# A change to a kernel

A Trainium2 kernel in Tile. Each change is traced through the code before it is run; then its result is given, and at the end why.

## The inputs

From the reference program:

~~~python
kernel_name = 'mk_xattn_ffn_d4_seqx_r8_a8e6a6'
~~~

The reference program's inputs, by name, type and shape:

~~~text
x: float32 [4, 512, 128]
ctx_1024: float32 [4, 77, 128]
mask_1xSxS2_ff0: float32 [1, 512, 77]
mask_BxSxS2_bk0: bool [4, 512, 77]
L0_xattn_fm_w: float32 [8, 8]
L0_xattn_fm_b: float32 [8]
L0_xattn_fc_w: float32 [128, 256]
L0_xattn_fc_b: float32 [128]
L0_ffn_Wg: float32 [128, 8]
L0_ffn_Ws1: float32 [128, 256]
L0_ffn_Ws3: float32 [128, 256]
L0_ffn_Ws2: float32 [256, 128]
L0_ffn_We1: float32 [8, 128, 256]
L0_ffn_We3: float32 [8, 128, 256]
L0_ffn_We2: float32 [8, 256, 128]
L1_xattn_Wq: float32 [128, 128]
L1_xattn_bq: float32 [128]
L1_xattn_Wk: float32 [128, 128]
L1_xattn_bk: float32 [128]
L1_xattn_Wv: float32 [128, 128]
L1_xattn_bv: float32 [128]
L1_xattn_Wo: float32 [128, 128]
L1_xattn_bo: float32 [128]
L1_ffn_gate_w: float32 [8, 128]
L1_ffn_gate_b: float32 [8]
L1_ffn_w1: float32 [8, 128, 512]
L1_ffn_b1: float32 [8, 512]
L1_ffn_w2: float32 [8, 512, 128]
L1_ffn_b2: float32 [8, 128]
L2_xattn_kernel_q: float32 [1, 1, 128, 128]
L2_xattn_kernel_k: float32 [1, 1, 128, 128]
L2_xattn_kernel_v: float32 [1, 1, 128, 128]
L2_xattn_bias_q: float32 [128]
L2_xattn_bias_k: float32 [128]
L2_xattn_bias_v: float32 [128]
L2_ffn_W1: float32 [512, 128]
L2_ffn_b1: float32 [512]
L2_ffn_W2: float32 [128, 512]
L2_ffn_b2: float32 [128]
L2_ffn_scale: float32 []
L3_xattn_Wq: float32 [128, 128]
L3_xattn_Wkv: float32 [128, 256]
L3_xattn_Wproj: float32 [128, 128]
L3_xattn_bproj: float32 [128]
L3_ffn_ln1_g: float32 [128]
L3_ffn_ln1_b: float32 [128]
L3_ffn_ln2_g: float32 [128]
L3_ffn_ln2_b: float32 [128]
L3_ffn_wq: float32 [128, 128]
L3_ffn_bq: float32 [128]
L3_ffn_wk: float32 [128, 128]
L3_ffn_bk: float32 [128]
L3_ffn_wv: float32 [128, 128]
L3_ffn_bv: float32 [128]
L3_ffn_wo: float32 [128, 128]
L3_ffn_bo: float32 [128]
L3_ffn_gate_w: float32 [128, 8]
L3_ffn_gate_b: float32 [8]
L3_ffn_w1: float32 [8, 128, 512]
L3_ffn_b1: float32 [8, 512]
L3_ffn_w2: float32 [8, 512, 128]
L3_ffn_b2: float32 [8, 128]
~~~

## The kernel

This version passes the check below. Parts that the changes do not touch are left out, as marked.

~~~python
import math
from contextlib import ExitStack
import concourse.bass as bass
import concourse.tile as tile
from concourse import mybir
from concourse._compat import with_exitstack
F32 = mybir.dt.float32
BF16 = mybir.dt.bfloat16
U8 = mybir.dt.uint8
I32 = mybir.dt.int32
AF = mybir.ActivationFunctionType
ALU = mybir.AluOpType
AX = mybir.AxisListType
B, S, D, NK, H = 4, 512, 128, 77, 16
NK1 = NK + 1
NT = S // 128
NG = 4
E = 8
CAP = max(1, math.ceil(1.25 * (B * S / E)))
EPS = 1e-5
TS = 256
# ... lines 22 to 24 left out
def _layout(names):
    at, offs = 0, {}
# ... lines 27 to 30 left out
PACKS = {
    "pc": [("m4", 4), ("m2", 2), ("t77", 6), ("t78", 6)],
    "pi": [("i77", 4 * NK), ("i78", 4 * NK1), ("i128", 512), ("sel", 4 * NK1), ("id", 128)],
    "p0": [("ident", 128), ("upper", 128), ("shift", 32), ("rev", 8), ("bd", 256), ("fc", 256),
           ("sgn", 1), ("fb", 1)],
    "p1": [("wg", 8), ("ws1", 256), ("ws3", 256), ("ws2", 256)],
    "p2": [("wq", 128), ("wk", 128), ("wv", 128), ("wo", 128), ("qb", 1), ("kb", 1)],
    "p3": [("wg", 8), ("w1", 4096), ("w2", 4096), ("b1", 32), ("b2", 8)],
    "p4": [("wq", 128), ("wk", 128), ("wv", 128), ("bq", 1), ("bk", 1), ("mask", 512)],
    "p5": [("w1", 512), ("w2", 512), ("b1", 4), ("scale", 1)],
    "p6": [("wq", 128), ("wk", 128), ("wv", 128), ("wo", 128)],
# ... lines 42 to 52 stand in the diff
def tile_kernel(ctx: ExitStack, tc: tile.TileContext, ins, out):
    nc = tc.nc
    wp = ctx.enter_context(tc.tile_pool(name="weights", bufs=1))
    res = ctx.enter_context(tc.tile_pool(name="residual", bufs=1))
    base = ctx.enter_context(tc.tile_pool(name="base", bufs=2))
    small = ctx.enter_context(tc.tile_pool(name="small", bufs=4))
    psc = ctx.enter_context(tc.tile_pool(name="psc", bufs=2, space=bass.MemoryType.PSUM))
    pmm = ctx.enter_context(tc.tile_pool(name="pmm", bufs=1, space=bass.MemoryType.PSUM))
    def load_pack(name, pool, tag):
        w = pool.tile([128, LAYOUTS[name][1]], F32, tag=tag, name=name)
        nc.sync.dma_start(out=w, in_=ins[name])
        offs = LAYOUTS[name][0]
        return lambda n: w[:, offs[n][0] : offs[n][1]]
    ctx_tok = wp.tile([NK, B, D], F32, tag="ctx_tok", name="ctx_tok")
    nc.sync.dma_start(out=ctx_tok, in_=ins["ctx"].rearrange("b k d -> k b d"))
    p0 = load_pack("p0", wp, "p0")
    cst = load_pack("pc", wp, "pc")
    xs = []
    for b in range(B):
        xb = res.tile([128, NT, D], F32, tag=f"x{b}", name=f"x{b}")
        nc.scalar.dma_start(out=xb, in_=ins["x"][b].rearrange("(i p) d -> p i d", p=128))
# ... lines 74 to 79 stand in the diff
    pr = load_pack("pr", wp, "pr")
    p4 = load_pack("p4", wp, "p4")
    p5 = load_pack("p5", wp, "p5")
    p6 = load_pack("p6", wp, "p6")
    p7 = load_pack("p7", wp, "p7")
    def row(n):
        return rows_t[0:1, ROW_LAYOUT[0][n][0] : ROW_LAYOUT[0][n][1]]
    ident = p0("ident")
    rev = p0("rev")
    ones = wp.tile([128, 128], F32, tag="ones", name="ones")
# ... lines 90 to 93 left out
    with tc.tile_pool(name="tmp", bufs=1) as tp:
# ... lines 95 to 104 left out
    onesb = wp.tile([128, 128], BF16, tag="onesb", name="onesb")
    nc.vector.memset(onesb, 1.0)
    route = ctx.enter_context(tc.tile_pool(name="route", bufs=1))
# ... lines 108 to 127 left out
    keep = early.enter_context(tc.tile_pool(name="keep", bufs=1))
    p3 = load_pack("p3", keep, "p3")
    m3s = []
    for i in range(2):
        m = wp.tile([128, NT, 128], BF16, tag=f"m3_{i}", name=f"m3_{i}")
        nc.gpsimd.memset(m, 0.0)
        m3s.append(m)
    banks = [0, 1, 2, 3]
    def mm_tile(k=None):
        if k is None:
            k = banks.pop(0)
            banks.append(k)
# ... lines 140 to 145 stand in the diff
        for i in range(NT):
            nc.vector.bn_stats(stats[:, i, :], xb[:, i, :])
        for i in range(NT):
            nc.vector.bn_aggr(mv[:, i, :], stats[:, i, :])
        std = small.tile([128, NT], F32, tag="std", name="std")
        nc.gpsimd.tensor_scalar(std, mv[:, :, 1], EPS, None, ALU.add)
        rstd = small.tile([128, NT], F32, tag="rstd", name="rstd")
        nc.gpsimd.tensor_tensor(rstd, std, power.to_broadcast([128, NT]), ALU.pow)
        if xhat is None:
# ... lines 155 to 160 left out
    def transposed(xhat, g=None, be=None, pool=None):
        ps = mm_tile()
        for i in range(NT):
            nc.tensor.transpose(ps[:, i * 128 : (i + 1) * 128], xhat[:, i, :], ident)
        if pool is None:
            hT = base.tile([128, S], F32, tag="hT", name="hT", bufs=3)
        else:
            hT = pool.tile([128, S], F32, tag="hT0", name="hT0", bufs=B)
# ... lines 169 to 176 left out
    for nk in (NK, NK1):
        ctx3[nk] = wp.tile([128, B, 3, nk], F32, tag=f"ctx3_{nk}", name=f"ctx3_{nk}")
        nc.gpsimd.memset(ctx3[nk], 0.0)
    for b in range(B):
        ps = mm_tile()
        nc.tensor.transpose(ps[:, :NK], ctx_tok[:, b, :], ident[:NK, :NK])
        nc.vector.tensor_copy(ctxT[:, b, :NK], ps[:, :NK])
        for nk in (NK, NK1):
            nc.gpsimd.tensor_copy(
                ctx3[nk][:, b, :, :NK], ctxT[:, b, None, :NK].to_broadcast([128, 3, NK])
            )
    def values3(pool, nk, wv, bias):
        a = (3 * nk + 1) // 2
        out = []
        for c, (off, n) in enumerate(((0, a), (a, 3 * nk - a), (0, nk))):
            vv = pool.tile([128, B * NG, 32], F32, tag=f"vv{c}", name=f"vv{c}", bufs=1)
            nc.gpsimd.memset(vv, 0.0)
            ps = mm_tile()
# ... lines 195 to 203 stand in the diff
                vh = vv[:, :, :27].rearrange("p x (r w) -> p x r w", w=9)
                nc.vector.tensor_tensor(
                    vh[:n, :, :, 0:8], pv[:n, :, 0:3, :],
                    tm[:, None, :, None].to_broadcast([n, B * NG, 3, 8]), ALU.mult,
                )
                nc.vector.tensor_copy(vh[:n, :, :, 8], tm[:, None, :].to_broadcast([n, B * NG, 3]))
            else:
                nc.vector.tensor_copy(vv[:n, :, 0:8], pv[:n, :, 3, :])
                nc.gpsimd.memset(vv[:n, :, 8:9], 1.0)
            out.append(vv)
        return out
    def head_keys(kbd, src, bias, mask, nh):
        for r in range(nh):
            o = kbd(r)
            if bias is None:
                if r % 2 == 0:
                    nc.scalar.mul(o, src, mask[:, r : r + 1])
                else:
                    nc.vector.tensor_scalar(o, src, mask[:, r : r + 1], None, ALU.mult)
            elif r % 2 == 0:
                nc.scalar.activation(o, src, AF.Identity, scale=mask[:, r : r + 1], bias=bias[:, r : r + 1])
            else:
                nc.vector.tensor_scalar(
                    o, src, mask[:, r : r + 1], bias[:, r : r + 1], ALU.mult, ALU.add
                )
    GAP = 2
    class Unit:
        def __init__(self, pool, b, slots, dv, scale, prepare, shape, finish, late=None):
            self.pool, self.b, self.slots, self.dv, self.scale = pool, b, slots, dv, scale
            self.prepare, self.shape, self.finish, self.late = prepare, shape, finish, late
            self.two = dv == 16
            self.mk, self.p, self.takes = None, {}, []
        def start(self):
# ... lines 237 to 243 stand in the diff
                    nc.tensor.matmul(sc[:, cols], lhsT=lhs, rhs=rhs, start=True, stop=self.mk is None)
            n = self.shape.width
            for g, sc in zip(pair, tiles):
                if self.mk is not None:
                    nc.tensor.matmul(
# ... lines 249 to 255 stand in the diff
            m4 = m3.rearrange("p q (g c) -> p q g c", g=NG)
            nc.vector.tensor_copy(m4[:, :, :, 0:4], mx)
            nc.vector.tensor_tensor(mx, mx, m4[:, :, :, 0:4], ALU.subtract)
            nc.vector.tensor_copy(m4[:, :, :, 4:8], mx)
            nc.vector.tensor_tensor(m4[:, :, :, 8:12], mx, m4[:, :, :, 4:8], ALU.subtract)
            yield GAP
            pm = mm_tile()
# ... lines 263 to 268 left out
        def scores_t(self, i, k):
            sc = sc_tile()
            n = self.shape.rows(i)
            for g in (2 * k, 2 * k + 1):
                lhs, rhs = self.shape.scores_t(self, i, g)
                nc.tensor.matmul(sc[:n, g % 2, :], lhsT=lhs, rhs=rhs, start=True, stop=False)
            return sc
        def exponentials(self, i, k, sc):
            n = self.shape.rows(i)
            cols = self.shape.owners(i)
# ... lines 279 to 292 left out
        def values(self, i, half):
# ... lines 294 to 299 left out
            cols = slice(0, S) if first else slice(half * 256, half * 256 + 256)
# ... lines 301 to 306 left out
            if done:
                if not self.takes:
                    self.o_tok = self.pool.tile([128, NT, H * self.dv], F32, tag="o_tok", name="o_tok")
# ... lines 310 to 314 left out
        def take(self, r0):
# ... lines 316 to 330 left out
            pv = po.rearrange("p (x c) -> p x c", c=32)[:, :, : nh * w]
            pv = pv.rearrange("p x (r e) -> p x r e", e=w)
# ... lines 333 to 350 left out
    side, waits = [], {}
# ... lines 352 to 354 left out
    def side_step(gen):
        try:
            waits[gen] = next(gen) or GAP
        except StopIteration:
            side.remove(gen)
    def side_drain(gen):
        while gen in side:
            side_step(gen)
    def turn():
        for gen in side:
            waits[gen] -= 1
        for gen in list(side):
            if waits[gen] <= 0:
                side_step(gen)
                return
# ... lines 370 to 376 stand in the diff
                starts[u] = units[u].start()
                side_add(starts[u])
        def score_slot(n, pair):
            if n >= len(seq):
                return
            u, i = seq[n]
            if i == 0 and pair[0] == 2:
# ... lines 384 to 390 stand in the diff
                u, i = seq[m]
                if i == units[u].shape.score_steps - 1:
                    readies[u] = units[u].ready()
                    side_add(readies[u], 1, front=True)
            for u in range(len(units)):
                begun = u == 0 or seq.index((u - 1, 0)) <= m
                if begun and (u < 3 or ends[u - 3] - 1 <= n):
# ... lines 398 to 403 stand in the diff
                    u, i = seq[n]
                    if i == 0:
                        side_drain(readies[u])
                    if i < units[u].shape.steps:
                        un = units[u]
                if 0 < n:
                    v, j = seq[n - 1]
                    if j < units[v].shape.steps:
                        old = units[v]
# ... lines 413 to 417 left out
                for k in range(2):
                    if un is not None:
                        sc = un.scores_t(i, k)
# ... lines 421 to 423 left out
                    if un is not None:
                        un.exponentials(i, k, sc)
                    if old is not None and old.values(j, k):
                        side_add(old.tail())
                        w = v + 2
                        if w < len(units) and units[w].late is not None:
                            lates[w] = units[w].late(units[w])
                            side_add(lates[w])
                    turn()
# ... lines 433 to 440 stand in the diff
            for i in range(NT):
                nc.tensor.transpose(
                    ps[:, i * 128 : (i + 1) * 128], o_tok[:, i, c * 128 : (c + 1) * 128], ident
                )
            nc.scalar.copy(aT[:, c, :], ps)
            yield
        ps = mm_tile()
        for i in range(NT):
# ... lines 449 to 457 stand in the diff
    class Cross:
        def __init__(self, nk, dv, kbd, vv, masks=None):
            self.nk, self.kbd, self.vv, self.masks = nk, kbd, vv, masks
            self.two = dv == 16
            self.qpt = 2 if self.two else 1
            self.hw = 4 // self.qpt * nk
            self.width = 4 * nk
            a = (3 * nk + 1) // 2
            if self.two:
                self.chunks = [(r * nk, nk, True, True, r) for r in range(4)]
            else:
                self.chunks = [
                    (0, a, True, False, 0), (a, 3 * nk - a, False, True, 0), (3 * nk, nk, True, True, 3)
                ]
            self.steps, self.score_steps = len(self.chunks), NT
            self.ind = ind[nk]
        def scores(self, un, i, g, t):
            r = slice(32 * g, 32 * g + 32)
            cols = slice(t * self.hw, (t + 1) * self.hw)
# ... lines 477 to 483 stand in the diff
            return self.chunks[i][1]
        def owners(self, i):
            off, n = self.chunks[i][:2]
            return slice(off, off + n)
        def scores_t(self, un, i, g):
# ... lines 489 to 491 left out
            r = slice(32 * g, 32 * g + 32)
# ... lines 493 to 495 left out
        def values(self, un, i, g):
            return self.vv(un.b, i, g)
    class Own:
        width, masks, steps, score_steps, qpt = S, None, 16, 16, 1
        def __init__(self):
            self.ind = ind[128]
        def scores(self, un, i, g, t):
            rs = slice(32 * g, 32 * g + 32)
            qc, r = i // 4, i % 4
# ... lines 505 to 511 stand in the diff
        def owners(self, i):
            return slice(i // 4 * 128, (i // 4 + 1) * 128)
        def scores_t(self, un, i, g):
            rs = slice(32 * g, 32 * g + 32)
            r, kc = i // 4, i % 4
            return un.kbd[rs, r, kc * 128 : (kc + 1) * 128], un.q[rs, :]
# ... lines 518 to 528 left out
        nc.vector.tensor_reduce(m, v, axis=AX.X, op=ALU.max)
# ... lines 530 to 533 left out
        nc.vector.tensor_reduce(m2, eq, axis=AX.X, op=ALU.max)
# ... lines 535 to 538 left out
    def after_all(i, others):
        for o in others:
            tc.add_manual_dep(i.ins, o.ins.name, DATA, reason="rows written one by one")
# ... lines 542 to 546 left out
    class Router:
# ... lines 548 to 597 left out
        def tiles(self, n):
# ... lines 599 to 620 left out
            at = route.tile([128, n], F32, tag="at", name="at")
# ... lines 622 to 633 left out
            nc.vector.tensor_tensor(le, cur, wide(v, n), ALU.mult)
            nc.vector.tensor_reduce(at, le, axis=AX.X, op=ALU.add)
            nc.vector.scalar_tensor_tensor(at, tl, -float(TS), at, ALU.mult, ALU.add)
            far = route.tile([128, n, 2], F32, tag="far", name=f"far_{self.k}")
            nc.vector.tensor_tensor(
                far, at[:, :, None].to_broadcast([128, n, 2]), wide(pr("sl"), n, 2), ALU.is_le
            )
            nc.vector.tensor_scalar(far, far, FAR, None, ALU.mult)
# ... lines 642 to 654 stand in the diff
        at = nc.sync.value_load(tab[0:1, 0, t : t + 1], min_val=0, max_val=xbuf.shape[0] - TS)
        src = xbuf[bass.ds(at, TS), :].rearrange("(p two) d -> p (two d)", two=2)
        after_all(nc.sync.dma_start(out=xt, in_=src), sent)
        wt = pool.tile([128, wcols], F32, tag="wt", name="wt", bufs=4)
        e = nc.sync.value_load(tab[0:1, 1, t : t + 1], min_val=0, max_val=(E - 1) * 128)
        nc.sync.dma_start(out=wt, in_=w[bass.ds(e, 128), :])
# ... lines 661 to 672 left out
    def route0(b):
        xr = base.tile([128, NT, 130], F32, tag="xr", name="xr")
        layernorm(xs[b], xr[:, :, :D])
        yield LN_GAP
        hT = transposed(xr[:, :, :D], pool=keep)
        hT0.append(hT)
# ... lines 679 to 685 stand in the diff
        oh1 = small.tile([128, NT, E], F32, tag="oh1", name="oh1", bufs=2)
        oh2 = small.tile([128, NT, E], F32, tag="oh2", name="oh2", bufs=2)
        m1 = first_max(oh1, gate, NT)
        gate2 = small.tile([128, NT, E], F32, tag="gate2", name="gate2", bufs=2)
        nc.vector.scalar_tensor_tensor(gate2, oh1, -4.0, gate, ALU.mult, ALU.add)
        m2 = first_max(oh2, gate2, NT)
        den = small.tile([128, NT], F32, tag="den", name="den")
        nc.vector.tensor_tensor(den, m1, m2, ALU.add)
# ... lines 694 to 697 left out
        at = small.tile([128, NT, E], F32, tag="at0", name="at0", bufs=2)
        places = yield from router0.count(b, both)
        nc.vector.tensor_tensor(at, places, wide(pr("reg"), NT), ALU.add)
        for k, (oh, m) in enumerate(((oh1, m1), (oh2, m2))):
            if k == 0:
                rows = xr
            else:
                rows = base.tile([128, NT, 130], F32, tag="xr2", name="xr2")
# ... lines 706 to 711 left out
            to = small.tile([128, NT], I32, tag="to", name="to")
            nc.vector.tensor_scalar(to, slot, -1.0, None, ALU.add)
            router0.send(rows, to)
    with tc.tile_pool(name="att0", bufs=2) as ap:
# ... lines 716 to 718 left out
        vb = row("vb0")
# ... lines 720 to 723 left out
        kbd0 = ap.tile([128, 2, B, 2, NK], F32, tag="kbd", name="kbd", bufs=1)
# ... lines 725 to 734 left out
        vv0 = ap.tile([NK, B, H, 32], F32, tag="vv", name="vv", bufs=1)
        nc.gpsimd.memset(vv0, 0.0)
        nc.gpsimd.memset(vv0[:, :, :, 16:17], 1.0)
        for b in range(B):
            ps = mm_tile()
            nc.tensor.matmul(ps[:NK, :256], lhsT=ctxT[:, b, :NK], rhs=bd, start=True, stop=False)
            nc.tensor.matmul(ps[:NK, :256], lhsT=ones[0:1, :NK], rhs=vb, start=False, stop=True)
            nc.scalar.activation(
                vv0[:, b, :, 0:16], ps[:NK, :256].rearrange("p (h e) -> p h e", e=16), AF.Exp
# ... lines 744 to 749 stand in the diff
            un.q = []
            for t in range(2):
                ps = mm_tile()
                nc.tensor.matmul(ps, lhsT=bd[:, t * 128 : (t + 1) * 128], rhs=hT, start=True, stop=True)
                q = ap.tile([128, S], F32, tag=f"q{t}", name=f"q{t}", bufs=3)
                nc.scalar.activation(q, ps, AF.Exp, bias=fb)
# ... lines 756 to 762 stand in the diff
            lambda b, c, g: vv0[:, b, 8 * (c // 2) + 2 * g + c % 2, :],
        )
        attend(
            [Unit(ap, b, NT, 16, 1.0 / math.sqrt(128.0), features, shape, finish0) for b in range(B)], 5, 4
        )
    with tc.tile_pool(name="moe0", bufs=2) as mpool:
        tab, far = router0.tiles(N0)
        def gated(hT, w1, w3, n):
            hid = mpool.tile([128, 2, n], F32, tag=f"hid{n}", name="hid")
            for c in range(2):
                cs = slice(c * 128, (c + 1) * 128)
                sc = sc_tile()
# ... lines 775 to 780 left out
        def shared(b):
            hid = gated(hT0[b], p1("ws1"), p1("ws3"), S)
            py = mm_tile()
            for i in range(NT):
                ts = slice(i * 128, (i + 1) * 128)
# ... lines 786 to 796 left out
        def layer1(t):
# ... lines 798 to 801 left out
            hT = mpool.tile([128, TS], F32, tag="hTt", name="hTt")
# ... lines 803 to 808 left out
        def layer2(t):
            hid, w, idx, wgt = first.pop(t)
            py = mm_tile()
# ... lines 812 to 827 left out
        for b in range(B):
            for k in range(2):
                yb = mpool.tile([128, NT, D], F32, tag="yb", name="yb", bufs=4)
                r0 = k * B * S + b * S
                after_all(
# ... lines 833 to 839 stand in the diff
        kbd = ap.tile([128, B, 4, nk], F32, tag="kbd", name="kbd", bufs=1)
        kbm = None
        if kb is not None:
            kbm = ap.tile([128, 4], F32, tag="kbm", name="kbm", bufs=1)
            nc.vector.tensor_scalar(kbm, cst("m4"), kb, None, ALU.mult)
        head_keys(lambda r: kbd[:, :, r, :], psv, kbm, cst("m4"), 4)
        vv = values3(ap, nk, pk("wv"), bv)
        ns = [(3 * nk + 1) // 2, 3 * nk // 2, nk]
        def prepare(un):
# ... lines 849 to 854 stand in the diff
            ps = mm_tile()
            nc.tensor.matmul(ps, lhsT=pk("wq"), rhs=hT, start=True, stop=True)
            q = ap.tile([128, S], F32, tag="q", name="q", bufs=3)
            if qb is None:
                nc.scalar.copy(q, ps)
            else:
                nc.scalar.activation(q, ps, AF.Identity, bias=qb)
            un.q = [q]
            yield
        shape = Cross(
            nk, 8, lambda b, t: kbd[:, b].rearrange("p r k -> p (r k)"),
            lambda b, c, g: vv[c][: ns[c], b * NG + g, :], masks,
        )
        attend([Unit(ap, b, NT, 8, 1.0 / math.sqrt(8.0), prepare, shape, finish) for b in range(B)], 5, 4)
    router1 = Router(1, xbuf1)
    kept1 = []
    def route1(b):
        xr = base.tile([128, NT, 258], F32, tag="xw", name="xw")
        layernorm(xs[b], xr[:, :, :D])
        nc.gpsimd.tensor_copy(xr[:, :, D : 2 * D], xs[b])
        kept1.append(nc.sync.dma_start(out=ybuf1[b * S : (b + 1) * S].rearrange("(i p) d -> p i d", p=128), in_=xs[b]))
        yield LN_GAP
# ... lines 877 to 883 stand in the diff
        nc.vector.tensor_tensor(lg, lg, lmax[:, :, None].to_broadcast([128, NT, E]), ALU.subtract)
        nc.scalar.activation(lg, lg, AF.Exp)
        top = small.tile([128, NT], F32, tag="top", name="top")
        nc.vector.tensor_reduce(top, lg, axis=AX.X, op=ALU.add)
        nc.vector.reciprocal(xr[:, :, 256], top)
        nc.vector.tensor_copy(xr[:, :, 257], pr("id")[:, b * NT : (b + 1) * NT])
        places = yield from router1.count(b, oh)
        pos = router1.pick(places, oh, "pos")
        first = router1.pick(wide(pr("cap"), NT), oh, "first")
        far = small.tile([128, NT], F32, tag="far1", name="far1")
        nc.vector.tensor_scalar(far, pos, CAP + 0.5, FAR, ALU.is_gt, ALU.mult)
        nc.vector.tensor_tensor(far, far, pos, ALU.add)
        to = small.tile([128, NT], I32, tag="to", name="to")
# ... lines 897 to 908 stand in the diff
        for cp in range(2):
            sc = sc_tile()
            for cc in range(2):
                c = cp + 2 * cc
                nc.tensor.matmul(
                    sc[:, cc, :n], lhsT=w1[:, c * 128 : (c + 1) * 128], rhs=hT, start=True, stop=True
# ... lines 915 to 919 left out
    def relu_layer2(pool, hid, w2, b2, n):
        py = mm_tile()
# ... lines 922 to 928 left out
    with tc.tile_pool(name="moe1", bufs=2) as mpool:
# ... lines 930 to 938 left out
        def layer1(e):
# ... lines 940 to 951 left out
            hT = mpool.tile([128, CAP], F32, tag="hTe", name="hTe")
# ... lines 953 to 957 left out
        def layer2(e):
            xe, idx, hid = held.pop(e)
            yT = relu_layer2(mpool, hid, p3("w2")[:, e * 512 :], p3("b2")[:, e : e + 1], CAP)
            pt = mm_tile()
            for i, (o, n) in enumerate(cuts):
                nc.tensor.transpose(pt[:n, i * D : (i + 1) * D], yT[:, o : o + n], ident)
            ye = mpool.tile([128, 3, D], F32, tag="ye", name="ye", bufs=3)
            for i, (o, n) in enumerate(cuts):
                nc.vector.scalar_tensor_tensor(
                    ye[:n, i, :], pt[:n, i * D : (i + 1) * D], xe[:n, i, 256:257], xe[:n, i, D : 2 * D],
# ... lines 968 to 973 stand in the diff
            if e:
                layer2(e - 1)
        for b in range(B):
            after_all(
                nc.sync.dma_start(out=xs[b], in_=ybuf1[b * S : (b + 1) * S].rearrange("(i p) d -> p i d", p=128)),
# ... lines 979 to 982 left out
    with tc.tile_pool(name="att2", bufs=2) as ap:
        kp = ap.tile([128, B, NK], F32, tag="kp2", name="kp2", bufs=1)
        ps = mm_tile()
        psv = ps[:, : B * NK].rearrange("p (b k) -> p b k", k=NK)
        nc.tensor.matmul(psv, lhsT=p4("wk"), rhs=ctxT[:, :, :NK], start=True, stop=True)
        nc.scalar.activation(kp, psv, AF.Relu, bias=p4("bk"))
# ... lines 989 to 991 left out
            nc.tensor.matmul(ps[:NK, :D], lhsT=ctxT[:, b, :NK], rhs=p4("wv"), start=True, stop=False)
            nc.tensor.matmul(ps[:NK, :D], lhsT=ones[0:1, :NK], rhs=row("bv2"), start=False, stop=True)
            nc.scalar.activation(vp[:, b, :], ps[:NK, :D], AF.Relu)
        for b in range(B):
            hT = transposed(layernorm(xs[b]))
# ... lines 997 to 1002 left out
            lt = ap.tile([NK, S], F32, tag="lt2", name="lt2")
            nc.scalar.activation(lt, ps[:NK, :], AF.Relu, scale=1.0 / math.sqrt(128.0))
            nc.vector.tensor_tensor(lt, lt, p4("mask")[:NK, :], ALU.add)
            ps = mm_tile()
            for i in range(NT):
                ts = slice(i * 128, (i + 1) * 128)
                nc.tensor.matmul(ps[:, ts], lhsT=lt[:, ts], rhs=vp[:, b, :], start=True, stop=True)
            xf = xs[b].rearrange("p i d -> p (i d)")
            nc.vector.scalar_tensor_tensor(xf, ps, 0.0, xf, ALU.max, ALU.add)
# ... lines 1012 to 1017 stand in the diff
            nc.tensor.matmul(ps[:32, :D], lhsT=p0("shift")[0:32, :], rhs=tok, start=True, stop=True)
            sh = fp.tile([32, D], F32, tag="sh", name="sh")
            nc.vector.tensor_scalar_mul(sh, ps[:32, :D], p5("scale")[0:32, :])
            c1 = fp.tile([32, 4, D], F32, tag="c1", name="c1")
            nc.vector.tensor_tensor(
                c1,
                sh[:, None, :].to_broadcast([32, 4, D]),
                ident[0:32, 2:10:2][:, :, None].to_broadcast([32, 4, D]),
# ... lines 1026 to 1043 left out
            for cp in range(2):
                sc = sc_tile()
                for cc in range(2):
                    c = 2 * cp + cc
                    nc.tensor.matmul(
                        sc[:, cc, :], lhsT=w1e[:, c * 128 : (c + 1) * 128], rhs=hT, start=True, stop=True
                    )
                for cc in range(2):
                    c = 2 * cp + cc
                    nc.scalar.activation(hid[:, c, :], sc[:, cc, :], AF.Gelu, bias=p5("b1")[:, c : c + 1])
            py = mm_tile()
            for i in range(NT):
                ts = slice(i * 128, (i + 1) * 128)
# ... lines 1057 to 1065 stand in the diff
        def mask_of(b):
            mtu = ap.tile([NK1, S], U8, tag="mtu", name="mtu")
            nc.sync.dma_start(out=mtu, in_=ins["mask_t"][b])
            mT = ap.tile([NK1, S], BF16, tag="mT", name="mT")
            nc.gpsimd.tensor_copy(mT, mtu)
# ... lines 1071 to 1078 stand in the diff
    def route3(b):
        y = ys[b]
        xr = base.tile([128, NT, 257], F32, tag="xw", name="xw")
        layernorm(y, xr[:, :, :D])
        nc.gpsimd.tensor_tensor(xr[:, :, D : 2 * D], xs[b], y, ALU.add)
        yield LN_GAP
# ... lines 1085 to 1091 stand in the diff
        nc.vector.tensor_copy(xr[:, :, 256], pr("id")[:, b * NT : (b + 1) * NT])
        at = small.tile([128, NT, E], F32, tag="at0", name="at0", bufs=2)
        places = yield from router3.count(b, oh)
        nc.vector.tensor_tensor(at, places, wide(pr("reg"), NT), ALU.add)
        slot = router3.pick(at, oh, "slot")
        to = small.tile([128, NT], I32, tag="to", name="to")
        nc.vector.tensor_scalar(to, slot, -1.0, None, ALU.add)
        router3.send(xr, to)
    ys = {}
    with tc.tile_pool(name="att4", bufs=2) as ap:
        vvs = []
        for i in range(2):
            vv = ap.tile([128, NT, 4, NG, 32], F32, tag=f"vv{i}", name=f"vv{i}", bufs=1)
            nc.gpsimd.memset(vv, 0.0)
            for r in range(4):
# ... lines 1107 to 1114 stand in the diff
            xhat = layernorm(xs[b])
            y = ys[b] = res.tile([128, NT, D], F32, tag=f"y{b}", name=f"y{b}")
# ... lines 1117 to 1122 stand in the diff
            ps = mm_tile()
            nc.tensor.matmul(ps, lhsT=p7("wq"), rhs=un.hT, start=True, stop=True)
            un.q = ap.tile([128, S], F32, tag="q", name="q", bufs=3)
            nc.scalar.activation(un.q, ps, AF.Identity, bias=p7("qb"))
# ... lines 1127 to 1149 stand in the diff
        tab, far = router3.tiles(N3)
        out_rows = out.rearrange("b s d -> (b s) d")
        given = []
        held = {}
        def layer1(t):
            xt, w = tile_rows(mpool, tab, xbuf3, ins["w3"], t, 257, 1029, router3.sent)
            ps = mm_tile()
            for i in range(2):
                nc.tensor.transpose(ps[:, i * 128 : (i + 1) * 128], xt[:, i, :D], ident)
            hT = mpool.tile([128, TS], F32, tag="hTt", name="hTt")
# ... lines 1160 to 1163 left out
        def layer2(t):
            xt, w, idx, hid = held.pop(t)
            yT = relu_layer2(mpool, hid, w[:, 512:1024], w[:, 1028:1029], TS)
            pt = mm_tile()
            for i in range(2):
                nc.tensor.transpose(pt[:, i * 128 : (i + 1) * 128], yT[:, i * 128 : (i + 1) * 128], ident)
            ye = mpool.tile([128, 2, D], F32, tag="ye", name="ye", bufs=3)
            nc.vector.tensor_tensor(
                ye, pt[:, :TS].rearrange("p (i d) -> p i d", i=2), xt[:, :, D : 2 * D], ALU.add
# ... lines 1173 to 1178 stand in the diff
            if t:
                layer2(t - 1)
def _host_layout(inputs):
    import numpy as np
    f = {k: np.asarray(v) for k, v in inputs.items()}
    z = lambda *s: np.zeros(s, np.float32)
    def rows_first(w, n):
        return w.reshape(n, 128, -1).transpose(1, 0, 2).reshape(128, -1)
    def col(v):
        return v.reshape(-1, 128).T
    ident = np.eye(128, dtype=np.float32)
# ... lines 1190 to 1207 left out
    for nk in (NK, NK1):
# ... lines 1209 to 1215 left out
    parts = {
# ... lines 1217 to 1226 left out
        "p2": dict(wq=f["L1_xattn_Wq"].T, wk=f["L1_xattn_Wk"].T,
                   wv=f["L1_xattn_Wv"].T, wo=f["L1_xattn_Wo"].T,
                   qb=col(f["L1_xattn_bq"]), kb=col(f["L1_xattn_bk"])),
        "p3": dict(wg=f["L1_ffn_gate_w"].T, w1=w1("L1_ffn_"), w2=rows_first(f["L1_ffn_w2"], 4 * E),
                   b1=col(f["L1_ffn_b1"]), b2=f["L1_ffn_b2"].T),
        "p4": dict(wq=f["L2_xattn_kernel_q"][0, 0], wk=f["L2_xattn_kernel_k"][0, 0],
                   wv=f["L2_xattn_kernel_v"][0, 0], bq=col(f["L2_xattn_bias_q"]),
                   bk=col(f["L2_xattn_bias_k"]), mask=mask),
        "p5": dict(w1=f["L2_ffn_W1"].T, w2=rows_first(f["L2_ffn_W2"].T, 4), b1=col(f["L2_ffn_b1"]),
                   scale=np.broadcast_to(f["L2_ffn_scale"].reshape(1, 1), (128, 1))),
        "p6": dict(wq=f["L3_xattn_Wq"], wk=f["L3_xattn_Wkv"][:, :128],
                   wv=f["L3_xattn_Wkv"][:, 128:], wo=f["L3_xattn_Wproj"]),
        "p7": dict(wq=f["L3_ffn_wq"], wk=f["L3_ffn_wk"], wv=f["L3_ffn_wv"],
                   wo=f["L3_ffn_wo"], qb=col(f["L3_ffn_bq"]), kb=col(f["L3_ffn_bk"]),
# ... lines 1241 to 1252 stand in the diff
        got = parts[name]
        assert all(got[n].shape == (128, w) for n, w in fields), name
# ... lines 1255 to 1263 stand in the diff
    mq[:, :, :NK] = m
    arrays["mask_t"] = np.ascontiguousarray(mq.transpose(0, 2, 1))
    arrays["x"] = np.ascontiguousarray(f["x"])
    arrays["ctx"] = np.ascontiguousarray(f["ctx_1024"])
    w3 = [f["L3_ffn_w1"], f["L3_ffn_w2"].reshape(E, 4, 128, 128).transpose(0, 2, 1, 3).reshape(E, 128, 512),
          f["L3_ffn_b1"].reshape(E, 4, 128).transpose(0, 2, 1), f["L3_ffn_b2"].reshape(E, 128, 1)]
    w0 = [f["L0_ffn_We1"], f["L0_ffn_We3"],
          f["L0_ffn_We2"].reshape(E, 2, 128, 128).transpose(0, 2, 1, 3).reshape(E, 128, 256)]
# ... lines 1272 to 1288 left out
~~~

## The check

Each version is built for the chip and then run in the instruction-level simulator with its race detector on. The run must end, and the outputs must be finite and agree with the reference within bounds. A version can fail by a data race, a semaphore race, a deadlock, NaN or inf, wrong values, a read of memory that it has not written, or a refusal by the build. The simulator fills memory that was never written with NaN and refuses most reads of bytes that still belong to an earlier tile. Tile gives a tile its slot at its first write; tiles of one tag take their slots in the order in which the code first writes them, while other ready work may be reordered; a deadlock over slots is found when the kernel is built.

## Change 1, to the kernel above

~~~diff
--- before.py
+++ after.py
@@ -42,11 +42,11 @@
     "p7": [("wq", 128), ("wk", 128), ("wv", 128), ("wo", 128), ("qb", 1), ("kb", 1),
            ("g1", 1), ("be1", 1), ("g2", 1), ("be2", 1)],
     "p8": [("wg", 8)],
+    "pb": [("fcb", 128), ("bv1", 128), ("bo1", 128), ("b2f", 128), ("bp3", 128), ("bv3", 128), ("bo3", 128)],
     "pr": [("cap", 8), ("reg", 8), ("thr", 8), ("tri", 64), ("ei", 8), ("tile", N0), ("sl1", 3), ("sl", 2),
-           ("id", B * NT)],
+           ("id", B * NT), ("gb1", 1), ("gb3", 1)],
 }
-ROWS = [("fcb", 128), ("vb0", 256), ("bv1", 128), ("bo1", 128), ("gb1", 8), ("bv2", 128), ("b2f", 128),
-        ("bp3", 128), ("bv3", 128), ("bo3", 128), ("gb3", 8)]
+ROWS = [("vb0", 256), ("bv2", 128)]
 LAYOUTS = {k: _layout(v) for k, v in PACKS.items()}
 ROW_LAYOUT = _layout(ROWS)
 @with_exitstack
@@ -74,6 +74,7 @@
         xs.append(xb)
     rows_t = wp.tile([1, ROW_LAYOUT[1]], F32, tag="rows", name="rows")
     nc.sync.dma_start(out=rows_t, in_=ins["rows"])
+    pb = load_pack("pb", wp, "pb")
     p1 = load_pack("p1", wp, "p1")
     p2 = load_pack("p2", wp, "p2")
     p8 = load_pack("p8", wp, "p8")
@@ -140,6 +141,14 @@
         return pmm.tile([128, 512], F32, tag=f"mm{k}", name=f"mm{k}")
     def sc_tile():
         return psc.tile([128, 2, 512], F32, tag="sc", name="sc")
+    steady = wp.tile([128, 512], BF16, tag="steady", name="steady")
+    nc.vector.memset(steady, 1.0)
+    def warm(n):
+        sc = sc_tile()
+        for j in range(n):
+            nc.tensor.matmul(sc[:, j % 2, :], lhsT=onesb, rhs=steady, start=True, stop=True)
+    def add_bias(xb, n):
+        nc.gpsimd.tensor_tensor(xb, xb, pb(n)[:, None, :].to_broadcast([128, NT, D]), ALU.add)
     def layernorm(xb, xhat=None):
         stats = small.tile([128, NT, 6], F32, tag="stats", name="stats")
         mv = small.tile([128, NT, 2], F32, tag="mv", name="mv")
@@ -195,9 +204,14 @@
             for b in range(B):
                 cols = slice(b * 128, (b + 1) * 128)
                 lhs = ctx3[nk][:, b].rearrange("p r k -> p (r k)")[:, off : off + n]
-                nc.tensor.matmul(ps[:n, cols], lhsT=lhs, rhs=wv, start=True, stop=bias is None)
-                if bias is not None:
-                    nc.tensor.matmul(ps[:n, cols], lhsT=ones[0:1, :n], rhs=bias, start=False, stop=True)
+                nc.tensor.matmul(ps[:n, cols], lhsT=lhs, rhs=wv, start=True, stop=True)
+            if bias is not None:
+                vb3 = pool.tile([128, B, D], F32, tag="vb3", name="vb3", bufs=1)
+                nc.vector.tensor_tensor(
+                    vb3[:n], ps.rearrange("p (b d) -> p b d", d=D)[:n],
+                    bias[:n, None, :].to_broadcast([n, B, D]), ALU.add,
+                )
+                ps = vb3.rearrange("p b d -> p (b d)")
             pv = ps.rearrange("p (x r e) -> p x r e", r=4, e=8)
             if c < 2:
                 tm = cst(f"t{nk}")[:n, 3 * c : 3 * c + 3]
@@ -237,7 +251,7 @@
             yield from self.prepare(self)
             self.mx = self.pool.tile([128, NT, NG, 4], F32, tag="mx", name="mx")
         def scores(self, i, pair):
-            tiles = [mm_tile(k) for k in (0, 1)]
+            tiles = [mm_tile() for g in pair]
             for t in range(self.shape.qpt):
                 for g, sc in zip(pair, tiles):
                     lhs, rhs, cols = self.shape.scores(self, i, g, t)
@@ -249,7 +263,24 @@
                         sc[:, :n], lhsT=self.mk[:, i * 128 : (i + 1) * 128], rhs=self.shape.masks[0],
                         start=False, stop=True,
                     )
-                self.shape.largest(self, i, g, sc[:, :n])
+                self.shape.largest(self, i, slice(g, g + 1), sc[:, None, :n])
+        def all_scores(self, i):
+            tiles = [sc_tile(), sc_tile()]
+            for t in range(self.shape.qpt):
+                for g in range(NG):
+                    lhs, rhs, cols = self.shape.scores(self, i, g, t)
+                    nc.tensor.matmul(
+                        tiles[g // 2][:, g % 2, cols], lhsT=lhs, rhs=rhs, start=True, stop=self.mk is None
+                    )
+            n = self.shape.width
+            for k, sc in enumerate(tiles):
+                if self.mk is not None:
+                    for g in (0, 1):
+                        nc.tensor.matmul(
+                            sc[:, g, :n], lhsT=self.mk[:, i * 128 : (i + 1) * 128], rhs=self.shape.masks[0],
+                            start=False, stop=True,
+                        )
+                self.shape.largest(self, i, slice(2 * k, 2 * k + 2), sc[:, :, :n])
         def ready(self):
             mx = self.mx
             m3 = m3s[self.b % 2]
@@ -370,7 +401,7 @@
     def attend(units, lead, turns):
         seq = [(u, i) for u, un in enumerate(units) for i in range(un.slots)]
         ends = [sum(un.slots for un in units[: u + 1]) for u in range(len(units))]
-        banks[:] = [3]
+        banks[:] = [0, 1, 3]
         starts, readies, lates = {}, {}, {}
         def launch(u):
             if u < len(units) and u not in starts:
@@ -384,7 +415,11 @@
                 launch(u)
                 side_drain(starts[u])
             if i < units[u].shape.score_steps:
-                units[u].scores(i, pair)
+                if n >= lead:
+                    units[u].scores(i, pair)
+                elif pair[0] == 2:
+                    units[u].all_scores(i)
+                    warm(3)
         def slot_end(n):
             m = n + lead
             if m < len(seq):
@@ -398,6 +433,9 @@
                     launch(u)
         with tc.manual_schedule(engines={mybir.EngineType.PE}):
             launch(0)
+            while starts[0] in side:
+                warm(8)
+                side_step(starts[0])
             for n in range(-lead, len(seq) + 1):
                 un = old = None
                 if 0 <= n < len(seq):
@@ -433,8 +471,9 @@
                 slot_end(n)
             while side:
                 turn()
+                warm(2)
         banks[:] = [0, 1, 2, 3]
-    def project_add(o_tok, nch, wo, bias, xb):
+    def project_add(o_tok, nch, wo, xb):
         aT = base.tile([128, 2, S], F32, tag="aT", name="aT", bufs=1)
         for c in range(nch):
             ps = mm_tile()
@@ -449,9 +488,9 @@
             ts = slice(i * 128, (i + 1) * 128)
             for c in range(nch):
                 nc.tensor.matmul(
-                    ps[:, ts], lhsT=aT[:, c, ts], rhs=wo[:, c * 128 : (c + 1) * 128], start=c == 0, stop=False
-                )
-            nc.tensor.matmul(ps[:, ts], lhsT=ones[0:1, :], rhs=bias, start=False, stop=True)
+                    ps[:, ts], lhsT=aT[:, c, ts], rhs=wo[:, c * 128 : (c + 1) * 128], start=c == 0,
+                    stop=c == nch - 1,
+                )
         xf = xb.rearrange("p i d -> p (i d)")
         nc.vector.tensor_tensor(xf, ps, xf, ALU.add)
         yield
@@ -477,7 +516,7 @@
             return un.q[t][r, i * 128 : (i + 1) * 128], self.kbd(un.b, t)[r, :], cols
         def largest(self, un, i, g, sc):
             nc.vector.tensor_reduce(
-                un.mx[:, i, g, :], sc.rearrange("p (r k) -> p r k", k=self.nk), axis=AX.X, op=ALU.max,
+                un.mx[:, i, g, :], sc.rearrange("p g (r k) -> p g r k", k=self.nk), axis=AX.X, op=ALU.max,
                 negate=True,
             )
         def rows(self, i):
@@ -505,7 +544,7 @@
             return un.q[rs, qc * 128 : (qc + 1) * 128], un.kbd[rs, r, :], slice(0, S)
         def largest(self, un, i, g, sc):
             nc.vector.tensor_reduce(
-                un.mx[:, i // 4, g, i % 4 : i % 4 + 1], sc, axis=AX.X, op=ALU.max, negate=True
+                un.mx[:, i // 4, g, i % 4], sc, axis=AX.X, op=ALU.max, negate=True
             )
         def rows(self, i):
             return 128
@@ -642,13 +681,18 @@
             return tab, far
     def logits(hT, wg, gb):
         ps = mm_tile()
+        nc.tensor.matmul(ps[:E, :], lhsT=wg, rhs=hT, start=True, stop=True)
+        lT = base.tile([E, S], F32, tag="lT", name="lT")
+        if gb is None:
+            nc.scalar.copy(lT, ps[:E, :])
+        else:
+            nc.scalar.activation(lT, ps[:E, :], AF.Identity, bias=gb)
+        yield
+        ps = mm_tile()
         for i in range(NT):
-            es = slice(i * E, (i + 1) * E)
-            nc.tensor.matmul(
-                ps[:, es], lhsT=hT[:, i * 128 : (i + 1) * 128], rhs=wg, start=True, stop=gb is None
-            )
-            if gb is not None:
-                nc.tensor.matmul(ps[:, es], lhsT=ones[0:1, :], rhs=gb, start=False, stop=True)
+            nc.tensor.transpose(
+                ps[:, i * E : (i + 1) * E], lT[:, i * 128 : (i + 1) * 128], ident[:E, :E]
+            )
         return ps[:, : NT * E]
     def tile_rows(pool, tab, xbuf, w, t, width, wcols, sent):
         xt = pool.tile([128, 2 * width], F32, tag="xt", name="xt", bufs=3)
@@ -679,7 +723,8 @@
         yield
         gate = small.tile([128, NT, E], F32, tag="gate", name="gate", bufs=2)
         gf = gate.rearrange("p i e -> p (i e)")
-        nc.scalar.activation(gf, logits(hT, p1("wg"), None), AF.Exp, scale=-1.0)
+        lg = yield from logits(hT, p1("wg"), None)
+        nc.scalar.activation(gf, lg, AF.Exp, scale=-1.0)
         yield
         nc.vector.tensor_scalar(gf, gf, 1.0, None, ALU.add)
         nc.vector.reciprocal(gf, gf)
@@ -744,6 +789,7 @@
             )
         def features(un):
             xhat = layernorm(xs[un.b])
+            add_bias(xs[un.b], "fcb")
             yield LN_GAP
             hT = transposed(xhat)
             yield
@@ -756,7 +802,7 @@
                 un.q.append(q)
                 yield
         def finish0(b, o_tok):
-            yield from project_add(o_tok, 2, p0("fc"), row("fcb"), xs[b])
+            yield from project_add(o_tok, 2, p0("fc"), xs[b])
             yield from route0(b)
         shape = Cross(
             NK, 16, lambda b, t: kbd0[:, t, b].rearrange("p r k -> p (r k)"),
@@ -833,7 +879,7 @@
                     nc.sync.dma_start(out=yb, in_=ybuf0[r0 : r0 + S].rearrange("(i p) d -> p i d", p=128)), given
                 )
                 nc.vector.tensor_tensor(xs[b], xs[b], yb, ALU.add)
-    def plain_cross(ap, nk, pk, kb, qb, bv, finish, mask_of=None, masks=None):
+    def plain_cross(ap, nk, pk, kb, qb, bv, bias, finish, mask_of=None, masks=None):
         ps = mm_tile()
         psv = ps[:, : B * nk].rearrange("p (b k) -> p b k", k=nk)
         nc.tensor.matmul(psv, lhsT=pk("wk"), rhs=ctxT[:, :, :nk], start=True, stop=True)
@@ -849,6 +895,7 @@
             if mask_of is not None:
                 un.mk = mask_of(un.b)
             xhat = layernorm(xs[un.b])
+            add_bias(xs[un.b], bias)
             yield LN_GAP
             hT = transposed(xhat)
             yield
@@ -877,7 +924,8 @@
         hT = transposed(xr[:, :, :D])
         yield
         lg = small.tile([128, NT, E], F32, tag="lg", name="lg", bufs=2)
-        nc.scalar.copy(lg.rearrange("p i e -> p (i e)"), logits(hT, p3("wg"), row("gb1")))
+        lt = yield from logits(hT, p3("wg"), pr("gb1")[:E])
+        nc.scalar.copy(lg.rearrange("p i e -> p (i e)"), lt)
         yield
         oh = small.tile([128, NT, E], F32, tag="oh1", name="oh1", bufs=2)
         lmax = first_max(oh, lg, NT)
@@ -897,12 +945,12 @@
         nc.vector.tensor_tensor(to, far, first, ALU.add)
         router1.send(xr, to)
     def finish1(b, o_tok):
-        yield from project_add(o_tok, 1, p2("wo"), row("bo1"), xs[b])
+        yield from project_add(o_tok, 1, p2("wo"), xs[b])
         yield from route1(b)
     with tc.tile_pool(name="att1", bufs=2) as ap:
         plain_cross(
-            ap, NK, p2, p2("kb"), p2("qb"), row("bv1"),
-            finish1,
+            ap, NK, p2, p2("kb"), p2("qb"), pb("bv1"),
+            "bo1", finish1,
         )
     def relu_layer1(pool, hT, w1, b1, n):
         hid = pool.tile([128, 4, n], F32, tag=f"hid{n}", name="hid")
@@ -968,6 +1016,7 @@
                     ALU.mult, ALU.add,
                 )
                 after_all(give_rows(ybuf1, ye[:n, i, :], idx[:n, i : i + 1], given), kept1)
+        warm(16)
         for e in range(E + 1):
             if e < E:
                 layer1(e)
@@ -1012,6 +1061,7 @@
     with tc.tile_pool(name="ffn2", bufs=2) as fp:
         for b in range(B):
             xhat = layernorm(xs[b])
+            add_bias(xs[b], "b2f")
             hT = transposed(xhat)
             tok = xhat[0:32, 0, :]
             ps = mm_tile()
@@ -1057,9 +1107,8 @@
                 for c in range(4):
                     nc.tensor.matmul(
                         py[:, ts], lhsT=hid[:, c, ts], rhs=w2e[:, c * 128 : (c + 1) * 128],
-                        start=c == 0, stop=False,
+                        start=c == 0, stop=c == 3,
                     )
-                nc.tensor.matmul(py[:, ts], lhsT=ones[0:1, :], rhs=row("b2f"), start=False, stop=True)
             xf = xs[b].rearrange("p i d -> p (i d)")
             nc.vector.tensor_tensor(xf, py, xf, ALU.add)
     with tc.tile_pool(name="att3", bufs=2) as ap:
@@ -1071,8 +1120,8 @@
             return mT
         sel = pb16("sel")[:NK1, :]
         plain_cross(
-            ap, NK1, p6, None, None, None,
-            lambda b, o_tok: project_add(o_tok, 1, p6("wo"), row("bp3"), xs[b]),
+            ap, NK1, p6, None, None, None, "bp3",
+            lambda b, o_tok: project_add(o_tok, 1, p6("wo"), xs[b]),
             mask_of, (sel, sel),
         )
     router3 = Router(3, xbuf3)
@@ -1085,7 +1134,8 @@
         hT = transposed(xr[:, :, :D], p7("g2"), p7("be2"))
         yield
         lg = small.tile([128, NT, E], F32, tag="lg", name="lg", bufs=2)
-        nc.scalar.copy(lg.rearrange("p i e -> p (i e)"), logits(hT, p8("wg"), row("gb3")))
+        lt = yield from logits(hT, p8("wg"), pr("gb3")[:E])
+        nc.scalar.copy(lg.rearrange("p i e -> p (i e)"), lt)
         yield
         oh = small.tile([128, NT, E], F32, tag="oh1", name="oh1", bufs=2)
         first_max(oh, lg, NT)
@@ -1107,8 +1157,6 @@
                 at = 9 * (r % 3) + 8
                 nc.gpsimd.memset(vv[:, :, r, :, at : at + 1], 1.0)
             vvs.append(vv)
-        kbm = ap.tile([128, 4], F32, tag="kbm", name="kbm", bufs=1)
-        nc.vector.tensor_scalar(kbm, cst("m4"), p7("kb"), None, ALU.mult)
         scale = 1.0 / math.sqrt(8.0)
         def begin(un):
             b = un.b
@@ -1117,6 +1165,7 @@
             nc.gpsimd.tensor_copy(y, xhat)
             yield LN_GAP
             xhat = layernorm(y)
+            add_bias(y, "bo3")
             yield LN_GAP
             un.hT = transposed(xhat, p7("g1"), p7("be1"))
             yield
@@ -1127,23 +1176,29 @@
             yield
             ps = mm_tile()
             nc.tensor.matmul(ps, lhsT=p7("wk"), rhs=un.hT, start=True, stop=True)
-            kbd = un.kbd = ap.tile([128, 4, S], F32, tag="kbd", name="kbd", bufs=3)
-            head_keys(lambda r: kbd[:, r, :], ps, kbm, cst("m4"), 4)
+            k = ap.tile([128, S], F32, tag="k", name="k", bufs=1)
+            nc.scalar.activation(k, ps, AF.Identity, bias=p7("kb"))
+            un.kbd = ap.tile([128, 4, S], F32, tag="kbd", name="kbd", bufs=3)
+            for r in range(4):
+                nc.gpsimd.tensor_scalar(un.kbd[:, r, :], k, cst("m4")[:, r : r + 1], None, ALU.mult)
             yield
         def own_values(un):
             ps = mm_tile()
             for i in range(NT):
                 ts = slice(i * 128, (i + 1) * 128)
-                nc.tensor.matmul(ps[:, ts], lhsT=un.hT[:, ts], rhs=p7("wv"), start=True, stop=False)
-                nc.tensor.matmul(ps[:, ts], lhsT=ones[0:1, :], rhs=row("bv3"), start=False, stop=True)
+                nc.tensor.matmul(ps[:, ts], lhsT=un.hT[:, ts], rhs=p7("wv"), start=True, stop=True)
             vv = un.vv = vvs[un.b % 2]
             pv = ps.rearrange("p (i g r e) -> p i r g e", g=NG, r=4, e=8)
+            bv = pb("bv3").rearrange("p (g r e) -> p r g e", g=NG, r=4)
             for r in range(4):
                 at = 9 * (r % 3)
-                nc.vector.tensor_copy(vv[:, :, r, :, at : at + 8], pv[:, :, r])
+                nc.vector.tensor_tensor(
+                    vv[:, :, r, :, at : at + 8], pv[:, :, r],
+                    bv[:, r][:, None].to_broadcast([128, NT, NG, 8]), ALU.add,
+                )
             yield
         def finish4(b, o_tok):
-            yield from project_add(o_tok, 1, p7("wo"), row("bo3"), ys[b])
+            yield from project_add(o_tok, 1, p7("wo"), ys[b])
             yield from route3(b)
         attend([Unit(ap, b, 16, 8, scale, begin, Own(), finish4, own_values) for b in range(B)], 18, 2)
     with tc.tile_pool(name="moe3", bufs=2) as mpool:
@@ -1173,6 +1228,7 @@
             )
             for i in range(2):
                 give_rows(out_rows, ye[:, i, :], idx[:, i : i + 1], given)
+        warm(16)
         for t in range(N3 + 1):
             if t < N3:
                 layer1(t)
@@ -1241,12 +1297,17 @@
                    g1=col(f["L3_ffn_ln1_g"]), be1=col(f["L3_ffn_ln1_b"]),
                    g2=col(f["L3_ffn_ln2_g"]), be2=col(f["L3_ffn_ln2_b"])),
         "p8": dict(wg=f["L3_ffn_gate_w"]),
+        "pb": {k: np.broadcast_to(f[n], (128, 128)) for k, n in dict(
+            fcb="L0_xattn_fc_b", bv1="L1_xattn_bv", bo1="L1_xattn_bo", b2f="L2_ffn_b2", bp3="L3_xattn_bproj",
+            bv3="L3_ffn_bv", bo3="L3_ffn_bo").items()},
         "pr": {k: np.broadcast_to(np.asarray(v, np.float32), (128, len(v))) for k, v in dict(
             cap=np.arange(E) * CAP - 1, reg=np.arange(E) * B * S, thr=np.arange(8) * TS, ei=np.arange(E),
             tri=np.tril(np.ones((E, E)), -1).reshape(-1), tile=np.arange(N0)).items()},
     }
     parts["pr"]["sl1"] = one(p[:, None] + np.array([0, 128, 256])[None])
     parts["pr"]["sl"] = one(2 * p[:, None] + np.arange(2)[None])
+    for k, n in (("gb1", "L1_ffn_gate_b"), ("gb3", "L3_ffn_gate_b")):
+        parts["pr"][k] = np.pad(f[n], (0, 128 - E)).reshape(128, 1)
     parts["pr"]["id"] = one(p[:, None] + 128 * np.arange(B * NT)[None])
     arrays = {}
     for name, fields in PACKS.items():
@@ -1255,9 +1316,7 @@
         arrays[name] = np.ascontiguousarray(np.concatenate([got[n] for n, _ in fields], axis=1))
     vb = z(H, 2, 8)
     vb[:] = f["L0_xattn_fm_b"]
-    rows = dict(fcb=f["L0_xattn_fc_b"], vb0=vb.reshape(-1), bv1=f["L1_xattn_bv"], bo1=f["L1_xattn_bo"],
-                gb1=f["L1_ffn_gate_b"], bv2=f["L2_xattn_bias_v"], b2f=f["L2_ffn_b2"],
-                bp3=f["L3_xattn_bproj"], bv3=f["L3_ffn_bv"], bo3=f["L3_ffn_bo"], gb3=f["L3_ffn_gate_b"])
+    rows = dict(vb0=vb.reshape(-1), bv2=f["L2_xattn_bias_v"])
     arrays["rows"] = np.concatenate([rows[n] for n, _ in ROWS]).reshape(1, -1)
     m = f["mask_BxSxS2_bk0"]
     mq = np.zeros((B, S, NK1), m.dtype)
~~~

### Trace

1. The diff in order.
- `PACKS`: new "pb" (7×128 columns); "pr" gains `gb1`, `gb3`; `ROWS` shrinks to `vb0`, `bv2`.
- `load_pack("pb", wp, "pb")`: one more DMA and tag.
- `steady` [128,512] BF16, `warm(n)` into an `sc` tile, `add_bias` on GpSimd.
- `values3`: the bias matmul becomes a DVE add into `vb3`, bufs=1.
- `scores`: rotating `mm_tile()`; `all_scores` on two `sc` tiles; `largest` takes a group slice.
- `attend`: `banks[:] = [0, 1, 3]`, `warm` at three places.
- `project_add` and ffn2: bias matmul removed, `stop` moved.
- `logits`: now a generator, with tile `lT` and transposes.
- callers: `add_bias` after `layernorm`, `yield from logits`.
- att4: tile `k`, GpSimd key masks, bias add in `own_values`.
- `warm(16)` before moe1 and moe3; host packs.

2. Host data. Does each new name have bytes? "pb" broadcasts seven bias vectors to (128,128); `fcb`, `bv1`, `bo1`, `b2f`, `bp3`, `bv3`, `bo3` match the PACKS order by name. `gb1` and `gb3` are `np.pad(f[n], (0, 128 - E)).reshape(128, 1)`, stored in `parts["pr"]` before the assertion loop. All are written by their DMA before use, through Tile's tracking. The printed removals cover each dropped row name, and `row("vb0")`, `row("bv2")` survive.

3. Space. "pb" adds 3584 B, `steady` 1024, `lT` 2×2048, `vb3` or `k` 2048; `rows` falls from 1296 to 384 floats, giving back 3648 B. The growth is about 7 KiB and the whole total cannot be formed from the printed lines. PSUM tags do not grow: `psc` 2×2 banks and `mm0..3`, eight banks.

4. `warm`. Is an unread tile a hazard? `warm(3)` writes `sc[:, 0]`, `sc[:, 1]`, `sc[:, 0]`, each `start=True, stop=True`, from `onesb` and `steady`, both memset. Nothing reads the result, and no bit state leaks, because every later group opens with `start=True`. The next owner of the slot also first writes from PE, and the Trainium skill says matmuls start and complete in program order. Different row tiles in one bank could collide, but the warm matmul uses all 128 rows, so a following 32-row tile is not a sibling row tile of the same mode. Closed.

5. `all_scores`. Score indices 0 to lead−1 are issued while the main `n` is negative, with no `scores_t`, if `score_slot` receives `n + lead` (the call is left out). Tiles: g=0,1 go to tile 0 banks 0,1; g=2,3 to tile 1. Each of the four row groups has its own bank. For dv=16, `qpt`=2, t=0 writes columns 0:154 and t=1 154:308; the second `start=True` clears bits but nothing accumulates there. For att3 each bank gets one start matmul, then the mask with `start=False` in that same bank, so the sum survives. The skipped pair (0,1) call leaves no hole in `mx`: the pair-2 call writes all four groups. Index 4 is unit 1, i=0; its `launch` and `side_drain` stand before the call, so `mx` and `q` exist.

6. `largest`. Cross output `un.mx[:, i, g, :]` is [128,2,4], input [128,2,4,77] reduced to [128,2,4]; in `scores` both are [128,1,4]. Own output `un.mx[:, i // 4, g, i % 4]` is [128,2] against [128,2,512]. Reading two PSUM banks in one DVE instruction is allowed; the Trainium skill says so. Three free dimensions match forms such as the `vh` operation in `values3`. It closes.

7. Bank rotation. Can a generator holding a bank block PE order? PE follows code order here, so a cycle needs a held bank whose last reader depends on a later PE instruction. `project_add` reads each `ps` before its yield; `transposed` and `own_values` fill and read in one step; `logits` copies to `lT` before its yield, and the second `ps` is read by the caller straight after `return`. Scores take two distinct banks of [0,1,3] and reduce in the same call. Bank 2 stays outside the rotation; its explicit user is in left-out lines, as are `count` and `ready`'s matmuls. No printed line forms a cycle.

8. `lT`. It is held across one yield with two buffers. A third live `lT` would have its ACT copy wait on a transpose later in PE order, and its `ps` could then stall a bank. Three tails would all have to stand at that one step. Tails start four slots apart for Cross and sixteen for Own, and the older stands earlier in `side`, so the printed scheduling does not line up three there. The extra yield lengthens a tail slightly; `xr` has two buffers. The exact turn count is partly left out, so a small risk remains.

9. `logits` values. `ps[:E, :]` is wg.T @ hT, [8,512]; the bias `pr("gb1")[:E]` is [8,1] fp32 per expert, legal for ACT. Transposes of [8,128] with `ident[:E, :E]` give [128,8] at columns i*8, the old layout. All three callers use `yield from`.

10. `add_bias`. GpSimd touches SBUF only: `xs[b]`, `y`, `pb`. It follows `layernorm`'s reads of the same tile, and Tile orders that WAR. Adding the bias before `project_add` gives the same sum, and `y` is biased only after its second `layernorm`. In ffn2 `xhat` is a separate tile already normalised. Nothing printed reads `xs[b]` between the bias and the projection.

11. `values3`. n is 116, 115, 77; `vb3[:n]` is written, and `pv[:n]` is all that is read. (b d) flattens to (x r e) with x=16, as PSUM had it. `vb3` with one buffer: c=1's write waits for c=0's DVE readers. Argument order: att1 passes `pb("bv1"), "bo1", finish1`, att3 `None, "bp3", lambda, mask_of, (sel, sel)`, matching the new signature.

12. att4. `k` = ps + kb by ACT, then four GpSimd multiplies by `m4` from SBUF: m·(k+kb) equals the old m·k + m·kb. One buffer of `k` is read within the same step. `bv` is [128,r,g,e]; `bv[:, r][:, None]` broadcasts to [128,4,4,8], matching `pv[:, :, r]`. Only one input is PSUM.

13. Weighing. No certain fault was found. The riskiest new access is the shared rotation of score and side tiles over banks 0, 1, 3 under fixed PE order; each printed user reads its bank out before yielding, which closes it. A slot deadlock from hidden generator lines is the leading alternative. The forecast is that the version passes.

Verdict before the run: it passes the check (chance of passing: 80 in 100).

### Result

The version passed the check. It also gave the right result on a Trainium2 chip.

## Why change 1 passed

A near version read memory that it had not written, or went out of bounds:

~~~text
RuntimeError: Attempt to read data for psum tensor mm0_3329 (id: 310) accessed memory that's potentially conflicting with
  - mm0_1945 (line 141, id: 216)
  - mm0_3239 (line 141, id: 304)
~~~

From that version to this one:

~~~diff
--- before.py
+++ after.py
@@ -209,5 +209,6 @@
                 vb3 = pool.tile([128, B, D], F32, tag="vb3", name="vb3", bufs=1)
                 nc.vector.tensor_tensor(
-                    vb3, ps.rearrange("p (b d) -> p b d", d=D), bias[:, None, :].to_broadcast([128, B, D]), ALU.add
+                    vb3[:n], ps.rearrange("p (b d) -> p b d", d=D)[:n],
+                    bias[:n, None, :].to_broadcast([n, B, D]), ALU.add,
                 )
                 ps = vb3.rearrange("p b d -> p (b d)")
~~~

In `values3`, each projection matmul writes only `ps[:n, cols]`. The printed sizes give n = 116, 115 and 77 when `nk` is 77, the only case here with a bias. With `ps` a [128, 512] tile from `mm_tile()`, rows n to 127 belong to that tile by allocation but hold no bytes written under its name.

The place most easily broken is the new DVE add that replaces the bias matmul. It reads `ps` as [n, B, D] through `ps.rearrange("p (b d) -> p b d", d=D)[:n]`, with `bias[:n, None, :]` and output `vb3[:n]`, so all three operands stop at row n. The later uses take `pv[:n]` only.

The near version differs in exactly that operation: `vb3`, whole `ps`, and `to_broadcast([128, B, D])`. Its message says tensor `mm0_3329` was read while the bytes still conflicted with earlier tiles `mm0_1945` and `mm0_3239`: rows its own matmuls had not written. Which of the three chunks raised it is not named; any of them likely would.

The rule, that most reads of bytes still belonging to an earlier tile are refused, comes from the check's text, and the message shows this read among them. No chip run of the near version is shown; the surplus rows of `vb3` would likely be discarded, since only `[:n]` is read afterwards.

The trace in hindsight. Step 11 decided it: it lists 116, 115 and 77 and says `vb3[:n]` is written and `pv[:n]` is all that is read. It does not say outright that the add's `ps` operand is also cut to `[:n]`, nor that rows n to 127 of `ps` are unwritten, so it reaches the point only in part.

One step is false. Step 10: "`y` is biased only after its second `layernorm`". In `begin` the bias follows the only `layernorm(y)` so far; the first call there normalises `xs[b]`.

Step 7 (bank users in `count` and `ready`), step 8 (order in `side`), step 5 (the call of `score_slot`) and step 10 (`xhat` a separate tile) rest on left-out lines. The pass settles the space and slot-deadlock doubts for this build.

To carry over. When a PSUM matmul result of n rows gets a new elementwise reader in place of an accumulating matmul, check that every operand of that reader stops at n, because the rows past n were not written under that tile.
